# A change to a kernel

A Trainium2 kernel in Tile. Each change is traced through the code before it is run; then its result is given, and at the end why.

## The inputs

From the reference program:

~~~python
kernel_name = 'mk_adj_preln_d2_adj_512_122af1'
def setup_inputs(seed: int = 0):
    np.random.seed(seed)
    _w = jnp.asarray
    def _rec_inputs():
        import jax
        import jax.numpy as jnp
        _gk = jax.random.key(seed)
        x = -0.0002928 + 1 * jax.random.normal(jax.random.fold_in(_gk, 1), (3327, 512), jnp.float32)
        _a = jax.random.bernoulli(jax.random.fold_in(_gk, 2), 0.00480914, (3327, 3327))
        _a = jnp.logical_or(_a, jnp.swapaxes(_a, -1, -2))
        _a = jnp.logical_or(_a, jnp.eye(3327, dtype=bool))
        _af = _a.astype(jnp.float32)
        _af = _af * jax.random.uniform(jax.random.fold_in(_gk, 3), (3327, 3327), jnp.float32, 0.05, 5.41998)
        adj = _af
        return x, adj
    x, adj = _rec_inputs()
    def _L0_gnn_setup():
        import jax, jax.numpy as jnp
        import numpy as np
        N = 8192
        D = 512
        key = jax.random.key(seed)
        ks = jax.random.split(key, 6)
        s = 1.0 / np.sqrt(D)
        return {'x': jax.random.normal(ks[0], (N, D), jnp.float32), 'spatial_encoding': jax.random.normal(ks[1], (N, N), jnp.float32), 'edge_encoding': jax.random.normal(ks[2], (N, N), jnp.float32), 'Wq': jax.random.normal(ks[3], (D, D), jnp.float32) * s, 'bq': jnp.zeros((D,), jnp.float32), 'Wk': jax.random.normal(ks[4], (D, D), jnp.float32) * s, 'bk': jnp.zeros((D,), jnp.float32), 'Wv': jax.random.normal(ks[5], (D, D), jnp.float32) * s, 'bv': jnp.zeros((D,), jnp.float32)}
    _L0_gnn_all = _L0_gnn_setup()
    _L0_gnn_in = {k: v for k, v in _L0_gnn_all.items() if k in ('Wq', 'bq', 'Wk', 'bk', 'Wv', 'bv', )}
    del _L0_gnn_all
    def _L1_gnn_setup():
        import jax, jax.numpy as jnp
        import numpy as np
        N = 4096
        D_IN = 512
        D_OUT = 512
        key = jax.random.key(seed)
        k1, k2, k3 = jax.random.split(key, 3)
        X = jax.random.normal(k1, (N, D_IN), dtype=jnp.float32)
        A = jax.random.uniform(k2, (N, N), dtype=jnp.float32)
        W = jax.random.normal(k3, (D_OUT, D_IN), dtype=jnp.float32) * (1.0 / np.sqrt(D_IN))
        return {'X': X, 'A': A, 'W': W}
    _L1_gnn_all = _L1_gnn_setup()
    _L1_gnn_in = {k: v for k, v in _L1_gnn_all.items() if k in ('W', )}
    del _L1_gnn_all
    return {
        "x": x,
        "adj": adj,
        "L0_gnn_Wq": _L0_gnn_in["Wq"],
        "L0_gnn_bq": _L0_gnn_in["bq"],
        "L0_gnn_Wk": _L0_gnn_in["Wk"],
        "L0_gnn_bk": _L0_gnn_in["bk"],
        "L0_gnn_Wv": _L0_gnn_in["Wv"],
        "L0_gnn_bv": _L0_gnn_in["bv"],
        "L1_gnn_W": _L1_gnn_in["W"],
    }
~~~

## The kernel

This version passes the check below. Parts that the changes do not touch are left out, as marked.

~~~python
import itertools
import math
from contextlib import ExitStack, contextmanager
import concourse.bass as bass
import concourse.tile as tile
from concourse import mybir
from concourse.masks import make_identity
from concourse._compat import with_exitstack
F32 = mybir.dt.float32
AF = mybir.ActivationFunctionType
ALU = mybir.AluOpType
AX = mybir.AxisListType
P = 128
# ... lines 14 to 17 left out
ORDER = ("p5", "p1", "p6", "p7", "p2", "p3", "p4")
# ... lines 19 to 21 left out
HALF = 13
PAIRS = 6
STRIPS = (0, 14)
HT = (7, 6)
H = tuple(n * P for n in HT)
# ... lines 27 to 41 left out
):
    nc = tc.nc
    N = out.shape[0]
    NP, D = x.shape
    DC = D // P
    NT = NP // P
    scale = 1.0 / math.sqrt(D)
    E = D // 2
# ... lines 50 to 55 left out
    arena = ctx.enter_context(tc.tile_pool(name="arena", bufs=1))
    banks = ctx.enter_context(tc.tile_pool(name="banks", bufs=1, space=bass.MemoryType.PSUM))
    def large(k, shape, name):
        return arena.tile(shape, F32, name=name, tag=f"large{k}")
    def mid(k, shape, name):
        return arena.tile(shape, F32, name=name, tag=f"mid{k}")
    def half(k, shape, name):
        return arena.tile(shape, F32, name=name, tag=f"half{k}")
    def bank(k, name):
        return banks.tile([P, BW], F32, name=name, tag=f"bank{k}")
    def ring(*slots):
        turn = itertools.cycle(slots)
        def take(shape, name):
            kind, k = next(turn)
            return kind(k, shape, name)
        return take
    @contextmanager
    def in_order(*engines):
        traced = nc.cur_bb.bb.instructions
        before = traced[-1]
        yield
        begin = next(k for k in reversed(range(len(traced))) if traced[k] is before) + 1
# ... lines 78 to 85 left out
    const = ctx.enter_context(tc.tile_pool(name="const", bufs=1))
    dram = ctx.enter_context(tc.tile_pool(name="dram", bufs=1, space=bass.MemoryType.DRAM))
    small = ctx.enter_context(tc.tile_pool(name="small", bufs=4))
    ident = const.tile([P, P], F32, name="ident")
    make_identity(nc, ident)
    mhalf = const.tile([P, 1], F32, name="mhalf")
    nc.vector.memset(mhalf, -0.5)
    ones = const.tile([P, 1], F32, name="ones")
    nc.vector.memset(ones, 1.0)
    pad = const.tile([P, 1], F32, name="pad")
    nc.vector.memset(pad, 0.0)
    if N < NP:
        nc.gpsimd.affine_select(pad, pad, pattern=[[0, 1]], compare_op=ALU.is_gt, fill=-1000.0,
                                base=N - (NT - 1) * P, channel_multiplier=-1)
    padding = const.tile([P, 1], F32, name="padding")
    nc.vector.tensor_scalar(padding, pad, -1e-3, None, op0=ALU.mult)
    bq_sb = const.tile([P, DC], F32, name="bq_sb")
    nc.sync.dma_start(bq_sb, bq)
    tot = const.tile([P, NT], F32, name="tot")
    E_AT = {"A12": 0, "A22": 1, "A11": 2, "S1": 3, "S3": 4, "S2": 5, "S4": 6}
    qd = dram.tile([P, DC, NP], F32, name="qd")
# ... lines 107 to 119 stand in the diff
        yield nc.vector.tensor_sub(b[6], b[1], b[3])
        yield nc.vector.tensor_sub(b[7], b[2], b[5])
    def diagonal(a, r0, c0):
        lo, hi = max(r0, c0), min(r0 + P, c0 + a.shape[-1])
        return (slice(lo - c0, hi - c0), ident[:, lo - r0 : hi - r0]) if lo < hi else None
    def norm(src):
        st = small.tile([P, 6], F32, name="st")
        nc.vector.bn_stats(st, src)
        mv = small.tile([P, 2], F32, name="mv")
        nc.vector.bn_aggr(mv, st)
        ve = small.tile([P, 1], F32, name="ve")
        nc.vector.tensor_scalar(ve, mv[:, 1:2], EPS, None, op0=ALU.add)
        rstd = small.tile([P, 1], F32, name="rstd")
        nc.gpsimd.tensor_tensor(rstd, ve, mhalf, op=ALU.pow)
        def bias():
            nb = small.tile([P, 1], F32, name="nb")
            nc.vector.scalar_tensor_tensor(nb, mv[:, 0:1], -1.0, rstd, op0=ALU.mult, op1=ALU.mult)
            return nb
        return rstd, bias
    PACKS = ((0, 4), (4, 3), (7, 3), (10, 3))
    TURN = (1, 2, 0, 3)
    A = {"m1": 0, "p2": 1, "p4": 2, "p5": 3, "p6": 4, "p7": 5, "p3": 6}
    B = {"m1": 0, "p2": 2, "p3": 3, "p5": 4, "p6": 5, "p7": 6, "p4": 7}
    hp = [large(k, [P, 7, 2, n * P], f"hp{k}") for k, (_, n) in enumerate(PACKS)]
    def h_of(t, product, c):
        k = next(k for k, (a, n) in enumerate(PACKS) if a <= t < a + n)
        o = (t - PACKS[k][0]) * P
        return hp[k][:, A[product], c, o : o + P]
    def psum_ring(*ks):
        turn = itertools.cycle(ks)
        return lambda name: bank(next(turn), name)
    x_bank, y_bank, z_bank, tp_bank = psum_ring(0, 1), psum_ring(2, 3), psum_ring(4, 5), psum_ring(6, 7)
    class Chain:
        before = None
        def __init__(self, product, first, more, last):
            X, Y, Z = x_bank("X"), y_bank("Y"), z_bank("Z")
            product(Y, "m1", True)
            first(0, Y, -1)
            product(Z, "p5", True)
            first(3, Z, -1)
            product(X, "p2", True)
            more(0, X)
            product(Y, "p6", False)
            first(1, Y, -1)
            Chain.finish()
            product(Z, "p3", False)
            more(1, Z)
            product(Y, "p7", False)
            more(3, Y)
            def rest():
                product(Y, "p4", False)
                first(2, Y, 1)
                last()
            Chain.before = rest
        @staticmethod
        def finish():
# ... lines 176 to 178 left out
    x_ring = ring(*((mid, k) for k in range(10, 15)), (half, 13), (half, 14))
    n_ring = ring(*((mid, k) for k in range(4)))
    def load_x(i, queue=nc.sync):
        xt = x_ring([P, D], "xt")
        queue.dma_start(xt, x[i * P : (i + 1) * P])
        return xt
    order = [(k, t + y * HALF) for k in TURN for t in range(PACKS[k][0], sum(PACKS[k])) for y in range(2)]
    first = {i: load_x(i, nc.scalar) for _, i in order[:6]}
    def blocks(slots, name):
        return [b[:, k] for b in (half(j, [P, 2, 2, E], name) for j in slots) for k in range(2)]
    w_q, w_k = ([half(k, [P, 2, D], name) for k in slots] for name, slots in (("wq", (0, 1)), ("wk", (2, 3))))
# ... lines 190 to 195 stand in the diff
    for c in range(DC):
        for r in range(DC):
            nc.tensor.matmul(ps[r], w_q[c // 2][:, c % 2, r * P : (r + 1) * P], w_k[c // 2][:, c % 2],
                             start=c == 0, stop=c == DC - 1)
    for r in range(DC):
        for z in range(2):
            nc.scalar.mul(M[2 * (r // 2) + z][:, r % 2], ps[r][:, z * E : (z + 1) * E], scale)
    pu = bank(4, "pu")
# ... lines 204 to 207 left out
    nc.vector.tensor_scalar(u, pu[:, :DC], scale, None, op0=ALU.mult)
    for _ in four_differences(M):
        pass
    nc.scalar.mul(M[0], M[0], -1.0)
    def h_transposed(k):
        a, n = PACKS[k]
        for _, i in (o for o in order if o[0] == k):
            xt = first.pop(i) if i in first else load_x(i)
            rstd, bias = norm(xt)
            ht = n_ring([P, D], "ht")
            nc.scalar.activation(ht, xt, AF.Relu, bias=bias(), scale=rstd)
            nc.gpsimd.dma_start(rowd[0][i], ht)
            pt = tp_bank("tp").rearrange("p (c e) -> p c e", c=DC)
            for c in range(DC):
                nc.tensor.transpose(pt[:, c], ht[:, c * P : (c + 1) * P], ident)
            w = slice((i % HALF - a) * P, (i % HALF - a + 1) * P)
            if i < HALF:
                nc.scalar.copy(hp[k][:, 0:2, :, w], pt.rearrange("p (a c) e -> p a c e", a=2))
            else:
# ... lines 227 to 232 stand in the diff
        a, n = PACKS[k]
        w = n * P
        qs = [half(8 + j, [P, 2, BW], "qs") for j in range(4)]
        def chain(o):
            def product(ps, name, start):
                for c in range(2):
                    nc.tensor.matmul(ps[:, :w], M[B[name]][:, c, o * P : (o + 1) * P], hp[k][:, A[name], c],
                                     start=start and c == 0, stop=c == 1, skip_group_check=True)
            def first(j, ps, sign):
                d = 2 * (j % 2) + o
                nc.scalar.activation(qs[j][:, o, :w], ps[:, :w], AF.Identity, bias=u[:, d : d + 1], scale=float(sign))
            def more(j, ps):
                nc.vector.tensor_add(qs[j][:, o, :w], qs[j][:, o, :w], ps[:, :w])
            def last():
                if o == 1:
                    for j in range(4):
                        y, z = divmod(j, 2)
                        i = (y * HALF + a) * P
                        nc.gpsimd.dma_start(qd[:, 2 * z : 2 * z + 2, i : i + w], qs[j][:, :, :w])
            Chain(product, first, more, last)
        for o in range(2):
            chain(o)
    h_transposed(TURN[0])
    for k, then in itertools.zip_longest(TURN, TURN[1:]):
        if then is not None:
            h_transposed(then)
        project_q(k)
    groups = [(1, 0), (0, 0), (0, 1), (1, 1)]
    g_rings = ring(*((mid, k) for k in range(4))), ring(*((mid, k) for k in range(4, 8)))
    o_ring = ring((mid, 8), (mid, 9))
    e_ring = ring((mid, 10), (mid, 11))
    acc_ring = ring((mid, 13), (mid, 14))
    q_slots = ((0, 14, 1, 2, 3, 4, 5, 6), (7, 14, 8, 9, 10, 11, 12, 13))
    def queries(n):
        s, q = groups[n]
        wd = Q[s]
        qt = [half(k, [P, 2, Q[0]], "qt")[:, :, :wd] for k in q_slots[n % 2][:4]]
# ... lines 270 to 274 left out
    def more_queries(n, qt):
        wd = Q[groups[n][0]]
        qt += [half(k, [P, 2, Q[0]], "qt")[:, :, :wd] for k in q_slots[n % 2][4:]]
        for _ in four_differences(qt):
            yield
        nc.scalar.mul(qt[0], qt[0], -1.0)
        yield
    def adjacency(s, q, t):
        wd, c = Q[s], q * Q[s]
        g = [take([P, 2, Q[0]], f"g{k}")[:, :, :wd] for k, take in enumerate(g_rings)]
        for k in range(2):
            r0, c0 = (k * HALF + t) * P, STRIPS[s] * P
            src = adjT[r0 : r0 + P, c0 : c0 + 2 * H[s]].rearrange("p (y w) -> p y w", y=2)
            nc.sync.dma_start(g[k], src[:, :, c : c + wd])
        return g
    class Pair:
        def __init__(self, n, t):
            self.n, self.t = n, t
            self.s, self.q = groups[n]
            self.wd, self.c = Q[self.s], self.q * Q[self.s]
            self.g = adjacency(self.s, self.q, t)
        def to(self, dst):
# ... lines 297 to 310 left out
        def multiply(self, qt):
            wd, g = self.wd, self.g
            a = [g[0][:, 0], g[0][:, 1], g[1][:, 0], g[1][:, 1]]
            def product(ps, name, start):
                for k in range(2):
                    nc.tensor.matmul(ps[:, :wd], h_of(self.t, name, k), qt[B[name]][:, k], start=start and k == 0,
                                     stop=k == 1, skip_group_check=True)
            def first(n, ps, sign):
                nc.vector.scalar_tensor_tensor(a[n], a[n], 2.0, ps[:, :wd], op0=ALU.mult,
                                               op1=ALU.add if sign > 0 else ALU.subtract)
                if n == 2:
                    nc.scalar.activation(g[1], g[1], AF.Exp, **({"bias": pad} if self.t == HALF - 1 else {}))
                    nc.gpsimd.dma_start(self.to(pd)[:, 0:2], g[1])
                beside[{0: 0, 3: 1, 1: 3, 2: 4}[n]]()
            def more(n, ps):
                nc.vector.tensor_add(a[n], a[n], ps[:, :wd])
                if n == 1:
                    nc.scalar.activation(g[0], g[0], AF.Exp)
                beside[{0: 2, 1: 5, 3: 6}[n]]()
            Chain(product, first, more, lambda: None)
# ... lines 331 to 344 left out
        def gather(self, m):
            if self.t == 0 and m == 0:
                Pair.acc = acc_ring([P, 2, Q[0]], "acc")[:, :, : self.wd]
            acc, new = Pair.acc, self.last if m else self.g[0][:, 1]
            if self.t == 0:
                nc.scalar.copy(acc[:, m], new)
            else:
                nc.vector.tensor_add(acc[:, m], acc[:, m], new)
# ... lines 353 to 366 left out
    steps = [(n, t) for n in range(len(groups)) for t in range(HALF)]
# ... lines 368 to 370 left out
    def beside_of(k):
# ... lines 372 to 374 left out
        def difference():
            if k < len(steps) and steps[k][1] >= 6:
                next(more_of, None)
# ... lines 378 to 387 left out
    for _ in more_queries(0, coming):
# ... lines 389 to 394 left out
    with in_order(*(e.engine for e in (nc.vector, nc.tensor, nc.gpsimd, nc.sync))):
        for k, (n, t) in enumerate(steps):
# ... lines 397 to 403 left out
            pairs[k].multiply(qt)
        k = len(steps)
        beside = beside_of(k)
        for what in beside[:2]:
            what()
        Chain.finish()
        for what in (*beside[5:], *beside_of(k + 1)[:2]):
            what()
    def totals():
        for m in range(2):
            pairs[len(steps_of_scores) - 1].total(m, bank(ROLE["p8"], "tot"))
        nc.sync.dma_start(tot, totd[0].rearrange("(i p) -> p i", p=P))
    steps_of_scores = steps
    ROLE = {"p1": 0, "p6": 2, "p7": 4, "p5": 6, "p2": 7, "p3": 1, "p4": 5, "p8": 3}
    def seven():
        return {r: bank(ROLE[r], r) for r in ("p1", "p6", "p7", "p5", "p2", "p3", "p4")}
    verdict = []
    def judge():
        if N < NP:
            other = small.tile([P, 1], F32, name="other")
            nc.vector.tensor_sub(other, tot[:, NT - 2 : NT - 1], tot[:, NT - 1 :])
            nc.vector.scalar_tensor_tensor(tot[:, NT - 1 :], other, padding, tot[:, NT - 1 :], op0=ALU.mult, op1=ALU.add)
        within = small.tile([P, NT], F32, name="within")
        nc.vector.tensor_scalar(within, tot, SMALL, None, op0=ALU.is_ge)
        good = small.tile([P, NT], F32, name="good")
        nc.vector.scalar_tensor_tensor(good, tot, LARGE, within, op0=ALU.is_le, op1=ALU.mult)
# ... lines 430 to 432 left out
        ps = bank(ROLE["p8"], "p8")
        nc.tensor.matmul(ps[:1, :NT], ones, good, start=True, stop=True)
        for k in range(2):
            nc.tensor.transpose(ps[:1, (k + 1) * P : (k + 2) * P], most[:, k : k + 1], ident)
        verdict.append(ps)
    def judged():
        ps, one = verdict[0], small.tile([1, 4], F32, name="one")
        nc.vector.reduce_sum(one[:, 0:1], ps[:1, :NT], axis=AX.X)
        nc.vector.tensor_reduce(one[:, 1:2], ps[:1, P : 2 * P], axis=AX.X, op=ALU.max)
        nc.vector.tensor_reduce(one[:, 2:3], ps[:1, 2 * P : 3 * P], axis=AX.X, op=ALU.min)
        nc.vector.scalar_tensor_tensor(one[:, 3:4], one[:, 2:3], RATIO, one[:, 1:2], op0=ALU.mult, op1=ALU.is_ge)
        nc.vector.scalar_tensor_tensor(one[:, 3:4], one[:, 0:1], NT * P - 0.5, one[:, 3:4], op0=ALU.is_ge, op1=ALU.mult)
# ... lines 445 to 473 stand in the diff
            n = PACKS[k][1]
            parts[k] = large(k, [P, n, 4, Q[0]], f"part{k}")
        return parts[k][:, j]
    def turns(*views):
        turn = itertools.cycle(views)
        return lambda: view(*next(turn))
# ... lines 480 to 486 stand in the diff
        free = [f.rearrange("p a w -> p (a w)") for f in free] + [mid(k, [P, H[0]], f"ct{k}") for k in range(10)]
        for s in range(2):
# ... lines 489 to 497 stand in the diff
    out_last = ring((half, 12), (half, 13), *spare[2:], (half, 14))
    def left(g, s, what, t):
        js = [HALF - 1] if t is None else [t, t + PAIRS]
        a = a_ring().rearrange("p a w -> p (a w)")[:, : len(js) * H[s]].rearrange("p (k w) -> p k w", k=len(js))
        for k, j in enumerate(js):
            if g == 0:
                nc.sync.dma_start(a[:, k], pd[s][j][:, E_AT[what], :])
                continue
            if what in SUMS:
                nc.sync.dma_start(a[:, k], sumd[s][j][:, SUMS.index(what), :])
                continue
            y, z = int(what[1]) - 1, int(what[2]) - 1
# ... lines 510 to 515 left out
    class Right:
        def __init__(self, g, r, t):
            self.g, self.r = g, r
            self.its = (HALF - 1,) if t is None else (t, t + PAIRS)
            self.n = len(self.its)
            self.t2 = t2d[g][PAIRS if t is None else t]
        def rows(self, dst, h, z):
            for k, i in enumerate(self.its):
                src = rowd[self.g][h * HALF + i]
                nc.sync.dma_start(dst[:, k], src if z is None else src[:, z * E : (z + 1) * E])
        def load(self):
            n, r = self.n, self.r
            self.b = b_ring([P, 8, P], "b")
            self.own = self.b[:, 0 : 2 * n].rearrange("p (k z) e -> p k (z e)", k=n)
            if r in ("p5", "p6"):
                self.two = r_ring([P, 2, D], "rows")[:, :n]
                self.rows(self.two, 0, None)
            if r in ("p7", "p4"):
                self.one = r_ring([P, 2, E], "rows")[:, :n]
                if r == "p7":
                    self.rows(self.one, 1, 1)
                else:
                    nc.sync.dma_start(self.one, self.t2[:, 0 : 2 * n].rearrange("p (k z) e -> p k (z e)", k=n))
            if r != "p5":
                self.rows(self.own, *{"p1": (0, 0), "p6": (1, 1), "p7": (0, 1), "p2": (1, 0), "p3": (1, 1), "p4": (1, 0)}[r])
        def make(self):
            own, r = self.own, self.r
            if r == "p5":
                nc.vector.tensor_sub(own, self.two[:, :, 0:E], self.two[:, :, E:D])
            if r == "p6":
                nc.vector.tensor_add(own, own, self.two[:, :, 0:E])
                nc.vector.tensor_sub(own, own, self.two[:, :, E:D])
                nc.gpsimd.dma_start(self.t2[:, 0 : 2 * self.n], self.b[:, 0 : 2 * self.n])
            if r in ("p7", "p4"):
                nc.vector.tensor_sub(own, own, self.one)
            if self.n == 2:
                for _ in four_differences([self.b[:, k] for k in range(8)]):
                    pass
    class Step:
        def __init__(self, g, r, s, t, right):
            self.g, self.r, self.s, self.t, self.right = g, r, s, t, right
        def load(self):
            self.a = left(self.g, self.s, A_OF[self.r], self.t)
        def sums(self):
# ... lines 560 to 580 stand in the diff
            return [ct[y][2 * z + k] for k in range(2)]
        place = {"p5": (1, 1), "p1": (0, 0)}.get(r)
        if place:
            to = region(*place)
        else:
            to = [cts["to"][k][:, :hw] for k in range(2)]
        p = {k: v[:, :qw] for k, v in ps.items()}
        lo, hi = slice(0, qw), slice(qw, hw)
        r11, r12, r21, r22 = region(0, 0), region(0, 1), region(1, 0), region(1, 1)
        def settle(w):
            for k in range(2):
                if r == "p6":
                    nc.vector.tensor_sub(r12[k][:, w], to[k][:, w], r11[k][:, w])
                elif r == "p7":
                    nc.vector.tensor_add(r21[k][:, w], to[k][:, w], r12[k][:, w])
                    nc.vector.tensor_sub(r12[k][:, w], r22[k][:, w], r12[k][:, w])
                    nc.vector.tensor_sub(r22[k][:, w], r21[k][:, w], r22[k][:, w])
                elif not place:
                    into = {"p2": r11, "p3": r12, "p4": r21}[r]
                    nc.vector.tensor_add(into[k][:, w], into[k][:, w], to[k][:, w])
        c11, c12, c21, c22 = to[0][:, lo], to[1][:, lo], to[0][:, hi], to[1][:, hi]
        nc.scalar.copy(c11, p["p1"])
        nc.vector.tensor_sub(c22, p["p6"], c11)
        nc.vector.tensor_add(c21, c22, p["p7"])
        nc.vector.tensor_sub(c12, c22, p["p5"])
        nc.vector.tensor_sub(c22, c21, p["p5"])
        nc.vector.tensor_add(c11, c11, p["p2"])
        nc.vector.tensor_sub(c12, p["p3"], c12)
        if r == "p4" and s == 1:
            settle(lo)
        nc.vector.tensor_add(c21, c21, p["p4"])
        nc.vector.tensor_add(c22, c22, p["p8"])
        return lambda: settle(hi if r == "p4" and s == 1 else slice(0, hw))
    def where(i):
        s = int(i >= STRIPS[1])
        return (s, *divmod(i - STRIPS[s], HT[s]))
    class Job:
        def __init__(self, k, s, j):
            self.k, self.s, self.j = k, s, j
        def load(self):
            s, j, w = self.s, self.j, H[self.s]
            self.a, self.b = (job_ring([P, H[0]], "job")[:, :w] for _ in range(2))
            r0, c0 = (self.k * HALF + j) * P, STRIPS[s] * P
            nc.sync.dma_start(self.a, sumd[s][j][:, 1 + self.k])
            nc.sync.dma_start(self.b, adjT[r0 : r0 + P, c0 : c0 + w])
            self.d = diagonal(self.b, r0, c0)
        def make(self):
            nc.vector.tensor_add(self.a, self.a, self.b)
# ... lines 629 to 660 stand in the diff
        xrs[i] = (xr_ring if spot is None else xr_last)([P, D], "xr")
        nc.scalar.dma_start(xrs[i][:, c0:c1], x1d[i][:, c0:c1])
    def finish(i, z=(0, 1), spot=None):
        s, y, k = where(i)
        n = min(P, N - i * P)
        c0, c1 = z[0] * E, (z[-1] + 1) * E
        xr = xrs[i]
        pt = bank(ROLE["p8"] if spot is None else spot, "pt")
        for d in range(c0 // P, c1 // P):
            nc.tensor.transpose(pt[:, d * P : (d + 1) * P], cts[s][y][d][:, k * P : (k + 1) * P], ident)
        o = (out_ring if spot is None else out_last)([P, D], "r")
        nc.scalar.activation(o[:, c0:c1], pt[:, c0:c1], AF.Relu, scale=sd[:, i : i + 1])
        nc.vector.tensor_add(o[:, c0:c1], o[:, c0:c1], xr[:, c0:c1])
        store(out[i * P : i * P + n, c0:c1], o[:n, c0:c1], n)
    every = (*range(PAIRS), None)
    rights = {(g, r, t): Right(g, r, t) for g in range(3) for r in ORDER for t in every}
    steps = [Step(g, r, s, t, rights[g, r, t]) for g in range(3) for r in ORDER for s in range(2) for t in every]
    between = {}
    def number_of(g, r, s, t):
        return ((g * len(ORDER) + r) * 2 + s) * len(every) + t
    def at(k, what, *args):
        between.setdefault(k, []).append((what, args))
    early = []
    for g in range(3):
        for n, r in enumerate(ORDER):
            for t, e in enumerate(every):
                k = number_of(g, n, 0, t)
                rh = rights[g, r, e]
                lead, make = (3, 2) if g and n == 0 else (5, 3)
                for what, when in ((rh.load, k - lead), (rh.make, k - make)):
                    if when < 0:
                        early.append(what)
                    else:
                        at(when, what)
    jobs = [Job(k, s, j) for k in range(2) for s in range(2) for j in range(HALF)]
    k0, k1 = number_of(0, 0, 1, 0), number_of(1, 5, 0, 0) - 4
    for n, job in enumerate(jobs):
# ... lines 698 to 737 stand in the diff
        if k + 3 < len(steps):
            steps[k + 3].load()
        if step.t == 0:
            banks_of.update(seven())
        if not cts:
# ... lines 743 to 756 stand in the diff
            run(k)
    for k in range(last, len(steps)):
        run(k)
    for i in range(20, NT):
        finish_load(i, (0,), True)
    for n, i in enumerate(range(20, NT)):
        finish(i, (0,), (0, 2, 4, 6, 7, 1)[n])
@with_exitstack
def general_kernel(
    ctx: ExitStack,
    tc: tile.TileContext,
    x: bass.AP,
    adj: bass.AP,
    adjT: bass.AP,
    wq: bass.AP,
    wk: bass.AP,
    wvT: bass.AP,
    bq: bass.AP,
    bv: bass.AP,
    w1T: bass.AP,
    out: bass.AP,
):
    nc = tc.nc
    N, D = x.shape
    DC = D // P
    NT = (N + P - 1) // P
    NB = (N + BW - 1) // BW
    TB = BW // P
    scale = 1.0 / math.sqrt(D)
    def rows(i):
        return min(P, N - i * P)
    def width(b):
        return min(BW, N - b * BW)
    def tiles_of(b):
        return range(b * TB, min(NT, (b + 1) * TB))
# ... lines 792 to 794 left out
    def load(dst, src, n):
        for a, z in pieces(n):
            nc.sync.dma_start(dst[a:z], src[a:z])
    def store(dst, src, n):
        for a, z in pieces(n):
            nc.gpsimd.dma_start(dst[a:z], src[a:z])
    const = ctx.enter_context(tc.tile_pool(name="const", bufs=1))
    held = ctx.enter_context(tc.tile_pool(name="held", bufs=1))
    work = ctx.enter_context(tc.tile_pool(name="work", bufs=2))
    psum = ctx.enter_context(tc.tile_pool(name="psum", bufs=2, space=bass.MemoryType.PSUM))
    dram = ctx.enter_context(tc.tile_pool(name="dram", bufs=1, space=bass.MemoryType.DRAM))
# ... lines 806 to 813 left out
    def h1(i):
        b, t = divmod(i, TB)
        return qh[b][: rows(i), :, t * P : (t + 1) * P]
    x1d = [dram.tile([rows(i), D], F32, name=f"x1d{i}") for i in range(NT)]
    def layernorm(dst, src, n):
# ... lines 819 to 824 left out
        rstd = work.tile([P, 1], F32, name="rstd")
        nc.gpsimd.tensor_tensor(rstd[:n], ve[:n], mhalf[:n], op=ALU.pow)
        nc.vector.tensor_scalar(dst, src, mv[:n, 0:1], rstd[:n], op0=ALU.subtract, op1=ALU.mult)
    with tc.tile_pool(name="kv", bufs=1) as kv:
        hT = [kv.tile([P, DC, width(b)], F32, name=f"hT{b}") for b in range(NB)]
        v = [kv.tile([P, D], F32, name=f"v{i}") for i in range(NT)]
        with tc.tile_pool(name="proj", bufs=1) as proj:
            def load_x(i):
                xt = proj.tile([P, D], F32, name="xt", bufs=4)
# ... lines 834 to 842 left out
            bv_sb = proj.tile([P, D], F32, name="bv_sb")
# ... lines 844 to 859 left out
            def h_transposed(b):
                for i in tiles_of(b):
                    n, t = rows(i), i % TB
                    xt = first[i] if b == 0 else load_x(i)
# ... lines 864 to 893 left out
        S = {}
        def scores(i):
# ... lines 896 to 904 left out
            xt = work.tile([P, D], F32, name="xr")
# ... lines 906 to 916 left out
            sums = work.tile([P, NB], F32, name="sums")
# ... lines 918 to 923 left out
            rs = work.tile([P, 1], F32, name="rs")
# ... lines 925 to 940 left out
        def attend(i):
            n = rows(i)
            _, xt, rs = S[i]
            ps = psum.tile([P, D], F32, name="av")
            sb = transposed(i, 0)
            for c in range(NB):
                now = sb
                if c + 1 < NB:
                    sb = transposed(i, c + 1)
                for k, j in enumerate(tiles_of(c)):
                    m = rows(j)
                    nc.tensor.matmul(ps[:n], now[:m, k, :n], v[j][:m], start=j == 0, stop=j == NT - 1)
            nc.vector.scalar_tensor_tensor(xt[:n], ps[:n], rs[:n], xt[:n], op0=ALU.mult, op1=ALU.add)
            store(x1d[i], xt[:n], n)
            y = work.tile([P, D], F32, name="y", bufs=1)
            layernorm(y[:n], xt[:n], n)
            nc.scalar.activation(h1(i), y[:n].rearrange("p (c e) -> p c e", c=DC), AF.Relu)
            del S[i]
# ... lines 959 to 964 left out
    with tc.tile_pool(name="conv", bufs=1) as conv:
        w1 = conv.tile([P, DC, D], F32, name="w1")
        nc.sync.dma_start(w1, w1T.rearrange("(c p) o -> p c o", p=P))
        ts = [conv.tile([P, D], F32, name=f"ts{i}") for i in range(NT)]
        dg = [conv.tile([P, 1], F32, name=f"dg{i}") for i in range(NT)]
        sd = [conv.tile([P, 1], F32, name=f"sd{i}") for i in range(NT)]
# ... lines 971 to 984 left out
        def temp(b, axt):
            for i in tiles_of(b):
                n, t = rows(i), i % TB
                ps = psum.tile([P, D], F32, name="av")
                for d in range(DC):
                    nc.tensor.matmul(ps[:n], axt[:, d, t * P : t * P + n], w1[:, d, :],
                                     start=d == 0, stop=d == DC - 1)
                nc.vector.tensor_scalar(ts[i][:n], ps[:n], sd[i][:n], None, op0=ALU.mult)
        waiting = None
        for b in range(NB):
            wd = width(b)
            acc = [psum.tile([P, BW], F32, name="mm", bufs=4) for _ in range(DC)]
            for j in range(NT):
# ... lines 998 to 1002 left out
                if j == 1 and waiting:
                    temp(*waiting)
# ... lines 1005 to 1009 left out
        for b in range(NB):
            its = tiles_of(b)
# ... lines 1012 to 1017 left out
            for j in range(NT):
# ... lines 1019 to 1024 left out
                if j == 1 and waiting:
                    temp(*waiting)
# ... lines 1027 to 1033 left out
def kernel(x, adj, L0_gnn_Wq, L0_gnn_bq, L0_gnn_Wk, L0_gnn_bk, L0_gnn_Wv, L0_gnn_bv, L1_gnn_W):
# ... lines 1035 to 1061 left out
    args, arrays = [], {}
    for name, a in ins.items():
        arrays[f"in_{name}_dram"] = a
        args.append(nc.dram_tensor(f"in_{name}_dram", a.shape, mybir.dt.from_np(a.dtype), kind="ExternalInput").ap())
    out = nc.dram_tensor("out_dram", x.shape, F32, kind="ExternalOutput").ap()
    with tile.TileContext(nc) as tc:
        with tc.tile_pool(name="flag", bufs=1) as flag:
# ... lines 1069 to 1075 left out
~~~

## The check

Each version is built for the chip and then run in the instruction-level simulator with its race detector on. The run must end, and the outputs must be finite and agree with the reference within bounds. A version can fail by a data race, a semaphore race, a deadlock, NaN or inf, wrong values, a read of memory that it has not written, or a refusal by the build. The simulator fills memory that was never written with NaN and refuses most reads of bytes that still belong to an earlier tile. Tile gives a tile its slot at its first write; tiles of one tag take their slots in the order in which the code first writes them, while other ready work may be reordered; a deadlock over slots is found when the kernel is built. The race detector takes semaphore waits and drains, with what follows from them, as order. Queue order serves between TensorE's matmuls and transposes, except in the row-tile case below; on another engine it does not order a compute instruction's write after an earlier compute instruction's read, whatever the distance. It also counts as data races, when nothing orders them, two engines on one PSUM bank and 32-partition quadrant, reads included; two matmuls from different row tiles of one tiling mode into one bank and quadrant; and two Pool instructions in which different Q7 cores both read or both write the same 16 partitions, the cores being counted from each operand's start partition. A wait on an engine's compute instruction covers its earlier compute instructions. Most reads of SBUF or PSUM bytes last written under another tensor's name are refused, padding included.

## Change 1, to the kernel above

~~~diff
--- before.py
+++ after.py
@@ -107,13 +107,14 @@
     pd = [[dram.tile([P, len(E_AT), H[s]], F32, name=f"p{s}_{t}") for t in range(HALF)] for s in range(2)]
     sumd = [[dram.tile([P, len(SUMS), H[s]], F32, name=f"sum{s}_{t}") for t in range(HALF)] for s in range(2)]
     totd = dram.tile([1, NP], F32, name="totd")
+    xbd = [dram.tile([P, D], F32, name=f"xb{i}") for i in range(NT)]
     x1d = [dram.tile([P, D], F32, name=f"x1d{i}") for i in range(NT)]
     rowd = [[dram.tile([P, D], F32, name=f"row{g}_{i}") for i in range(NT)] for g in range(3)]
     t2d = [[dram.tile([P, 4, P], F32, name=f"t2{g}_{t}") for t in range(PAIRS + 1)] for g in range(3)]
     def four_sums(o, g):
-        nc.vector.tensor_add(o[:, 0:2], g[:, 0:4:3], g[:, 1:2].to_broadcast([P, 2, g.shape[-1]]))
-        nc.vector.tensor_add(o[:, 2], o[:, 1], g[:, 0])
-        nc.vector.tensor_add(o[:, 3], o[:, 2], g[:, 2])
+        yield nc.vector.tensor_add(o[:, 0:2], g[:, 0:4:3], g[:, 1:2].to_broadcast([P, 2, g.shape[-1]]))
+        yield nc.vector.tensor_add(o[:, 2], o[:, 1], g[:, 0])
+        yield nc.vector.tensor_add(o[:, 3], o[:, 2], g[:, 2])
     def four_differences(b):
         yield nc.vector.tensor_sub(b[4], b[0], b[1])
         yield nc.vector.tensor_add(b[5], b[3], b[4])
@@ -190,6 +191,8 @@
     for c in range(DC):
         for w, src in ((w_q, wq), (w_k, wk)):
             nc.sync.dma_start(w[c // 2][:, c % 2], src[c * P : (c + 1) * P])
+    bv_sb = half(12, [P, D], "bv_sb")
+    nc.scalar.dma_start(bv_sb, bass.AP(tensor=bv.tensor, offset=bv.offset, ap=[[0, P], [1, D]]))
     M = blocks(range(4, 8), "M")
     u = const.tile([P, DC], F32, name="u")
     ps = [bank(k, "mm") for k in range(DC)]
@@ -227,6 +230,8 @@
                 nc.scalar.copy(hp[k][:, 2, :, w], pt[:, 2:4])
                 nc.vector.tensor_add(hp[k][:, 3, :, w], hp[k][:, 2, :, w], pt[:, 0:2])
                 nc.vector.tensor_add(hp[k][:, 5, :, w], hp[k][:, 0, :, w], pt[:, 0:2])
+            nc.vector.tensor_add(xt, xt, bv_sb)
+            nc.gpsimd.dma_start(xbd[i], xt)
         nc.vector.tensor_add(hp[k][:, 4], hp[k][:, 3], hp[k][:, 0])
         nc.vector.tensor_add(hp[k][:, 6], hp[k][:, 1], hp[k][:, 4])
     def project_q(k):
@@ -445,29 +450,36 @@
         nc.vector.tensor_scalar(bad, one[:, 3:4], 0.5, None, op0=ALU.is_lt)
     sd = const.tile([P, NT], F32, name="sd")
     rs = const.tile([P, NT], F32, name="rs")
+    nsd = const.tile([P, NT], F32, name="nsd")
+    nrs = const.tile([P, NT], F32, name="nrs")
+    W = []
     def weights(src):
-        w = [half(k, [P, 2, D], "w") for k in (12, 13)]
-        for c in range(DC):
-            nc.sync.dma_start(w[c // 2][:, c % 2], src[c * P : (c + 1) * P])
-        return [w[c // 2][:, c % 2] for c in range(DC)]
+        if not W:
+            W.extend(blocks((7, 12, 13, 14), "w")[k] for k in (0, 7, 1, 2, 3, 4, 5, 6))
+        for z in range(2):
+            for y in range(2):
+                block = src[z * E : (z + 1) * E, y * E : (y + 1) * E]
+                nc.sync.dma_start(W[2 * z + y], block.rearrange("(c p) e -> p c e", p=P))
+        differences.append(four_differences(W))
+    differences = []
+    def difference():
+        next(differences[-1])
+    def turn_sign():
+        nc.scalar.mul(W[0], W[0], -1.0)
     mh = const.tile([P, NT], F32, name="mh")
     nc.vector.memset(mh, -0.5)
     dg = const.tile([P, NT], F32, name="dg")
-    bvs = []
     def prepare():
-        wv_w1.append(weights(wvT))
-        bvs.append(half(11, [P, D], "bv_sb"))
-        nc.sync.dma_start(bvs[0], bass.AP(tensor=bv.tensor, offset=bv.offset, ap=[[0, P], [1, D]]))
+        weights(wvT)
         LD = adjT.shape[1]
         with nc.allow_non_contiguous_dma(reason="the diagonal, once"):
             nc.sync.dma_start(dg, bass.AP(tensor=adjT.tensor, offset=adjT.offset, ap=[[LD + 1, P], [P * (LD + 1), NT]]))
     def prepared():
         nc.vector.reciprocal(rs, tot)
+        nc.vector.tensor_scalar(nrs, rs, -1.0, None, op0=ALU.mult)
         nc.vector.tensor_scalar(dg, dg, 1.0, None, op0=ALU.add)
         nc.gpsimd.tensor_tensor(sd, dg, mh, op=ALU.pow)
-    wv_w1 = []
-    def other_weights():
-        wv_w1.append(weights(w1T))
+        nc.scalar.mul(nsd, sd, -1.0)
     parts = {}
     def view(k, j):
         if k not in parts:
@@ -480,7 +492,7 @@
     a_ring = turns((0, 0), (0, 1), (0, 2), (0, 3), (1, 0))
     o_ring3 = turns((1, 1), (1, 2), (2, 0))
     b_ring = ring(*((half, k) for k in (0, 1, 2, 3, 8, 9, 10)))
-    r_ring = ring(*((half, k) for k in (4, 5, 6, 7)))
+    r_ring = ring(*((half, k) for k in (4, 5, 6)))
     cts = {}
     def set_up():
         free = [view(k, j)[:, 2 * m : 2 * m + 2] for k, j in ((2, 2), (3, 0), (3, 1), (3, 2)) for m in range(2)]
@@ -489,9 +501,8 @@
             cts[s] = [[free.pop()[:, : H[s]] for d in range(DC)] for y in range(2)]
         cts["to"] = [free.pop() for k in range(2)]
     spare = [(mid, k) for k in range(10, 15)]
-    job_ring = ring(*spare[2:], (half, 14))
-    h_ring = ring(*spare[:2])
-    ts_ring = ring(*spare[:3])
+    job_ring = ring(*spare[1:])
+    ts_ring = ring(*spare)
     xr_ring = ring(*spare[:3], (half, 14))
     out_ring = ring((half, 12), (half, 13), *spare[3:])
     xr_last = ring(*((half, k) for k in (4, 5, 6, 7)), (mid, 10), (mid, 11))
@@ -560,21 +571,21 @@
             if self.t is None:
                 return
             self.o = o_ring3()[:, :, : Q[self.s]]
-            four_sums(self.o, self.a.rearrange("p k y w -> p (k y) w"))
+            yield from four_sums(self.o, self.a.rearrange("p k y w -> p (k y) w"))
         def multiply(self, ps):
             a, b, w = self.a, self.right.b, Q[self.s]
             if self.t is None:
                 for k, (y, z) in enumerate(((0, 0), (0, 1), (1, 0), (1, 1))):
-                    nc.tensor.matmul(ps[("p2", "p3", "p4", "p8")[k]][:, :w], b[:, z], a[:, 0, y],
-                                     start=k == 3, stop=True)
+                    yield nc.tensor.matmul(ps[("p2", "p3", "p4", "p8")[k]][:, :w], b[:, z], a[:, 0, y],
+                                           start=k == 3, stop=True)
                 return
             o = self.o
             for r, i, m in (
                 ("p1", 0, a[:, 0, 0]), ("p6", 5, o[:, 2]), ("p7", 6, o[:, 0]), ("p5", 4, o[:, 1]),
                 ("p2", 2, a[:, 1, 0]), ("p3", 3, o[:, 3]), ("p4", 7, a[:, 1, 1]),
             ):
-                nc.tensor.matmul(ps[r][:, :w], b[:, i], m, start=self.t == 0,
-                                 stop=self.t == PAIRS - 1 and r in ("p1", "p5", "p6", "p7"))
+                yield nc.tensor.matmul(ps[r][:, :w], b[:, i], m, start=self.t == 0,
+                                       stop=self.t == PAIRS - 1 and r in ("p1", "p5", "p6", "p7"))
     def gather(ct, r, s, ps):
         hw, qw = H[s], Q[s]
         def region(y, z):
@@ -629,32 +640,65 @@
             if self.d:
                 nc.vector.tensor_add(self.a[:, self.d[0]], self.a[:, self.d[0]], self.d[1])
             nc.gpsimd.dma_start(sumd[self.s][self.j][:, 2 + self.k], self.a)
-    def times_weights(i, w):
-        s, y, k = where(i)
-        ps = bank(ROLE["p8"], "p8")
-        for d in range(DC):
-            nc.tensor.matmul(ps, cts[s][y][d][:, k * P : (k + 1) * P], w[d], start=d == 0, stop=d == DC - 1)
-        return ps
-    xts = {}
-    def attend_load(i):
-        xts[i] = view(2, 1).rearrange("p a w -> p (a w)")[:, len(xts) % 3 * D :][:, :D]
-        nc.scalar.dma_start(xts[i], x[i * P : (i + 1) * P])
-    def attend(i):
-        xt, ps = xts[i], times_weights(i, wv_w1[0])
-        nc.vector.scalar_tensor_tensor(xt, ps, rs[:, i : i + 1], xt, op0=ALU.mult, op1=ALU.add)
-        nc.vector.tensor_add(xt, xt, bvs[0])
-        nc.gpsimd.dma_start(x1d[i], xt)
-        normed[i] = norm(xt)
-    def attended(i):
-        h1 = h_ring([P, D], "h1")
-        nc.scalar.activation(h1, xts[i], AF.Relu, bias=normed[i][1](), scale=normed[i][0])
-        nc.gpsimd.dma_start(rowd[1][i], h1)
-    normed = {}
-    def temp(i):
-        ps = times_weights(i, wv_w1[1])
-        ts = ts_ring([P, D], "ts")
-        nc.scalar.mul(ts, ps, sd[:, i : i + 1])
-        nc.gpsimd.dma_start(rowd[2][i], ts)
+    PARTS = (("m1", 0, True, 0, -1), ("p2", 1, True, 0, 1), ("p6", 0, False, 1, -1), ("p5", 1, True, 3, -1),
+             ("p7", 0, False, 3, 1), ("p3", 1, False, 1, 1), ("p4", 0, False, 2, 1))
+    class Weighted:
+        def __init__(self, *its):
+            self.its = its
+        def sums(self):
+            a11, a12, a21, a22 = self.blocks = [
+                [cts[s][y][2 * z + c][:, k * P : (k + 1) * P] for c in range(2)]
+                for s, y, k in map(where, self.its) for z in range(2)
+            ]
+            self.o = half(11, [P, 4, 2, P], "rows")
+            for k, x, y in ((1, a21, a22), (2, None, a11), (0, a11, a21), (3, None, a12)):
+                for c in range(2):
+                    nc.vector.tensor_add(self.o[:, k, c], self.o[:, {2: 1, 3: 2}[k], c] if x is None else x[c], y[c])
+        def start(self):
+            self.ps = bank(ROLE["p8"], "pw").rearrange("p (k e) -> p k e", k=2)
+        def multiply(self, j):
+            name, k, new, _, _ = PARTS[j]
+            left = {"m1": 0, "p2": 1, "p4": 3}.get(name)
+            for c in range(2):
+                a = self.o[:, {"p7": 0, "p5": 1, "p6": 2, "p3": 3}[name], c] if left is None else self.blocks[left][c]
+                nc.tensor.matmul(self.ps[:, k], a, W[B[name]][:, c], start=new and c == 0, stop=c == 1,
+                                 skip_group_check=True)
+        def part(self, j):
+            _, k, _, n, sign = PARTS[j]
+            i = self.its[n // 2]
+            return self.to[n // 2][:, n % 2 * E : (n % 2 + 1) * E], slice(i, i + 1), self.ps[:, k], sign
+    class Attended(Weighted):
+        places = itertools.cycle(((0, 1), (2, 3)))
+        def load(self):
+            v = view(2, 1).rearrange("p a w -> p (a w)")
+            places = [*(v[:, n * D : (n + 1) * D] for n in range(3)), W[1].rearrange("p a e -> p (a e)")]
+            self.to = [places[n] for n in next(Attended.places)]
+            for i, xt in zip(self.its, self.to):
+                nc.scalar.dma_start(xt, xbd[i])
+        def read(self, j):
+            to, i, ps, sign = self.part(j)
+            nc.vector.scalar_tensor_tensor(to, ps, (rs if sign > 0 else nrs)[:, i], to, op0=ALU.mult, op1=ALU.add)
+        def close(self):
+            for i, xt in zip(self.its, self.to):
+                nc.gpsimd.dma_start(x1d[i], xt)
+        def norm(self, k):
+            self.normed = getattr(self, "normed", []) + [norm(self.to[k])]
+        def then(self):
+            for i, xt, (rstd, bias) in zip(self.its, self.to, self.normed):
+                nc.scalar.activation(xt, xt, AF.Relu, bias=bias(), scale=rstd)
+                nc.gpsimd.dma_start(rowd[1][i], xt)
+    class Temp(Weighted):
+        def load(self):
+            self.to = [ts_ring([P, D], "ts") for _ in self.its]
+        def read(self, j):
+            to, i, ps, sign = self.part(j)
+            if j in (0, 2, 3, 6):
+                nc.scalar.mul(to, ps, (sd if sign > 0 else nsd)[:, i])
+            else:
+                nc.vector.scalar_tensor_tensor(to, ps, sd[:, i], to, op0=ALU.mult, op1=ALU.add)
+        def close(self):
+            for i, ts in zip(self.its, self.to):
+                nc.gpsimd.dma_start(rowd[2][i], ts)
     xrs = {}
     def finish_load(i, z=(0, 1), spot=None):
         c0, c1 = z[0] * E, (z[-1] + 1) * E
@@ -698,40 +742,52 @@
         k = k0 + n * (k1 - k0) // len(jobs)
         at(k, job.load)
         at(k + 2, job.make)
-    def rows(g, k, i, *z):
+    weighted = {}
+    def rows(k, i, *z):
+        at(k - 1, finish_load, i, *z)
+        at(k, finish, i, *z)
+    def pair(g, k, *its):
+        w = weighted[k] = (Attended, Temp)[g](*its)
+        at(k - 1, w.load)
+        at(k - 1, w.sums)
         if g == 0:
-            at(k - 1, attend_load, i)
-            at(k, attend, i)
-            at(k + 1, attended, i)
-        elif g == 1:
-            at(k, temp, i)
-        else:
-            at(k - 1, finish_load, i, *z)
-            at(k, finish, i, *z)
-    for g in range(3):
-        for t, i in {2: 0, 3: 1, 4: 2, 5: 3}.items():
-            rows(g, number_of(g, 5, 1, t), i)
-        for t, i in enumerate((4, 5, 6, 14, 15, 16)):
-            rows(g, number_of(g, 6, 0, t), i)
-        for t, its in {1: (7,), 2: (8, 9), 3: (10,), 4: (11, 12), 5: (13,)}.items():
-            for i in its:
-                rows(g, number_of(g, 6, 1, t), i)
-        if g < 2:
-            for k, i in enumerate((*range(20, 26), *range(17, 20))):
-                rows(g, number_of(g + 1, 0, 0, 0) + 2 * k, i)
+            at(k + 1, w.norm, 0)
+            at(k + 1, w.norm, 1)
+            at(k + 1, w.then)
+    for g in range(2):
+        for (n, r, s, t), its in {
+            (0, 5, 1, 2): (0, 1), (0, 5, 1, 4): (2, 3),
+            (0, 6, 0, 1): (4, 5), (0, 6, 0, 3): (6, 14), (0, 6, 0, 5): (15, 16),
+            (0, 6, 1, 2): (7, 8), (0, 6, 1, 3): (9, 10), (0, 6, 1, 5): (11, 12),
+            (1, 0, 0, 2): (13, 19), (1, 0, 0, 4): (20, 21),
+            (1, 0, 1, 1): (22, 23), (1, 0, 1, 3): (24, 25), (1, 0, 1, 5): (17, 18),
+        }.items():
+            pair(g, number_of(g + n, r, s, t), *its)
+    for t, i in {2: 0, 3: 1, 4: 2, 5: 3}.items():
+        rows(number_of(2, 5, 1, t), i)
+    for t, i in enumerate((4, 5, 6, 14, 15, 16)):
+        rows(number_of(2, 6, 0, t), i)
+    for t, its in {1: (7,), 2: (8, 9), 3: (10,), 4: (11, 12), 5: (13,)}.items():
+        for i in its:
+            rows(number_of(2, 6, 1, t), i)
     for t, i in enumerate((17, 18, 19)):
-        rows(2, number_of(2, 6, 1, t), i)
+        rows(number_of(2, 6, 1, t), i)
     for t, i in enumerate(range(20, NT)):
-        rows(2, number_of(2, 4, 0, t), i, (1,))
+        rows(number_of(2, 4, 0, t), i, (1,))
     for k, what in ((1, totals), (2, prepare), (6, prepared), (8, judge), (9, judged)):
         at(k, what)
-    at(number_of(1, 1, 0, 4), other_weights)
+    at(number_of(1, 1, 0, 4), weights, w1T)
+    for k in (number_of(0, 1, 0, 0), number_of(1, 2, 0, 0)):
+        for n in range(4):
+            at(k + n, difference)
+        at(k + 4, turn_sign)
     for k in range(3):
         steps[k].load()
     for what in early:
         what()
     for k in range(2):
-        steps[k].sums()
+        for _ in steps[k].sums():
+            pass
     banks_of = {}
     def run(k):
         step = steps[k]
@@ -743,14 +799,33 @@
             set_up()
         if step.t is None:
             banks_of["p8"] = bank(ROLE["p8"], "p8")
-        step.multiply(banks_of)
-        rest = gather(cts[step.s], step.r, step.s, banks_of) if step.t is None else None
-        if k + 2 < len(steps):
-            steps[k + 2].sums()
-        if rest:
-            rest()
-        for what, args in between.get(k, ()):
-            what(*args)
+        w = weighted.get(k)
+        sums = steps[k + 2].sums() if k + 2 < len(steps) else iter(())
+        others = between.get(k, ())
+        if w is None:
+            for _ in step.multiply(banks_of):
+                pass
+            rest = gather(cts[step.s], step.r, step.s, banks_of) if step.t is None else None
+            for _ in sums:
+                pass
+            if rest:
+                rest()
+            for what, args in others:
+                what(*args)
+            return
+        w.start()
+        done, n = 0, 3 + len(others)
+        for j, _ in enumerate(step.multiply(banks_of)):
+            w.multiply(j)
+            w.read(j)
+            while done < (j + 1) * n // len(PARTS):
+                if done < 3:
+                    next(sums, None)
+                else:
+                    what, args = others[done - 3]
+                    what(*args)
+                done += 1
+        w.close()
     last = number_of(2, 6, 1, 0)
     with in_order(*(e.engine for e in (nc.vector, nc.tensor, nc.gpsimd, nc.scalar, nc.sync))):
         for k in range(last):
~~~

### Trace

**Step 1, hunks in order.**
- New DRAM tiles `xbd`. `four_sums` becomes a generator of 3 yields.
- `bv_sb` moves to tag `half12`, loaded early on the scalar queue.
- `h_transposed` adds `bv_sb` to `xt` in place and stores `xbd[i]`.
- New `nsd`, `nrs`. `W` is eight [P,2,E] blocks on halves 7, 12, 13, 14, with `difference` and `turn_sign`.
- `r_ring` loses half 7. `job_ring` and `ts_ring` are reshuffled over mids 10–14, and `h_ring` goes.
- `sums` and `multiply` become generators.
- `times_weights`, `attend` and `temp` become `Weighted`, `Attended`, `Temp`: half 11 for `o`, and bank 3 (`ROLE["p8"]`) split in two halves of 256 columns.
- The schedule becomes `pair`. `run` interleaves weighted products with the step's own.

**Step 2, generators.** Does any instruction get lost? `four_sums` runs its add before each yield, and `run` calls `next(sums, None)` for `done` = 0, 1, 2, so all three adds are issued. With t not None, `step.multiply` yields 7 times, equal to `len(PARTS)`, and at j=6 the bound is 7*n//7 = n, so every other item also runs. Weighted keys have t from 1 to 5, never index 6. Unweighted steps exhaust both generators.

**Step 3, `xbd` and `bv_sb`.** `xt` is read by `bn_stats` and the activation before `nc.vector.tensor_add(xt, xt, bv_sb)`; those are tracked accesses. `bv_sb` is written by its DMA before the first `h_transposed`. Half 12 is next taken by `qt` through `q_slots[1]`, traced after all projections. `xbd[i]` is written for all 26 tiles and read much later. This closes with `nc.gpsimd.dma_start(xbd[i], xt)`.

**Step 4, W.** Who writes the eight blocks? `weights` loads `W[2*z+y]` = `W[0..3]`, [P,2,256] each from a 256×256 block. Four `difference` calls at steps 14–17 make `W[4..7]`, and `turn_sign` at 18 negates `W[0]`. The first Attended is at number_of(0,5,1,2) = 79. The reload is at 98+14+4 = 116, after the last Attended at 98+12 = 110 and its `then` at 111. The second differences run at 126–129, and Temp begins at 177. `W[1]` serves as a landing place for `xt`: `B` takes 0, 2, 3, 4, 5, 6, 7 and never 1, so after `b[4]` and `b[6]` it is free.

**Step 5, tag half11.** Can one pair's `o` be overtaken by the next, with one buffer? Pairs (7,8) and (9,10) sit at steps 93 and 94, so `sums` of the second is among the others of 93. The others there: job 28's `make` (loaded at 7+84 = 91), then `load`, then `sums`; n = 6. Bounds are 0,1,2,3,4,5,6, so the new `sums` is item 5 and runs at j=6, after product j=5 (`p3`), the last reader of the old `o`; `p4` reads `blocks[3]`. At 191 there are two others, n = 5, bounds 0,1,2,2,3,4,5: again `sums` lands at j=6. No cycle.

**Step 6, ready operands and late overwrites.** Rows 0, 1 need p3 of strip 0, gathered at the end of (5,0); their `sums` is at (5,1,1). Rows 7, 8 need p4 of strip 0, gathered at (6,0,None), with `sums` at (6,1,1). Row 13 is read at (0,0,2) of the next g, before p5's gather at (0,0,None) rewrites region (1,1). Rows 17, 18 are read at (0,1,5), before p1 rewrites region (0,0). Right p5 of g=1 loads rows 3, 9 at step 98; pair (9,10) stored at 95. All in time.

**Step 7, `r_ring` with three slots.** At step j the make for t=j+3 was registered before the load for t=j+5, so at most two rows tiles besides the new one are pending. Three slots hold.

**Step 8, the algebra.** `o[1]`=a21+a22, `o[2]`=that+a11, `o[0]`=a11+a21, `o[3]`=`o[2]`+a12, matching `hp` indices 3, 4, 5, 6. `PARTS` signs repeat Chain's `first(0,Y,-1)`, `first(1,Y,-1)`, `more(3,Y)`, `first(2,Y,1)`. So half 0 of the bank must hold m1, then m1+p6, then m1+p6+p7, then m1+p6+p7+p4. Half 1 holds p2, then p5, then p5+p3.

**Step 9, the flags in one bank.** Chain keeps X, Y, Z in three banks. Here `self.ps = bank(ROLE["p8"], "pw").rearrange("p (k e) -> p k e", k=2)` is one 2 KiB bank: half 0 is bytes 0–1023 and half 1 bytes 1024–2047. What does p2's `start=new and c == 0` do to half 0? The Trainium skill's PSUM page states that a matmul marked first clears the written bits of the whole bank on the quadrants it writes, whichever bytes it covers, and that a later unmarked matmul overwrites where the bit is clear. By hand:
- j=0, m1, half 0: c=0 marked, c=1 adds. Half 0 = m1, bits set. The read of output 0 is right.
- j=1, p2, half 1, marked: all bits of the bank clear, then half 1's are set.
- j=2, p6, half 0, `new` False: c=0 meets clear bits and overwrites m1; c=1 adds. Half 0 = p6, not m1+p6. Output 1 is wrong.
- j=3, p5, half 1, marked: half 0's bits clear again.
- j=4, p7: overwrites; half 0 = p7 only, so output 3 lacks m1+p6.
- j=5, p3: half 1's bits are still set from p5, so p5+p3 is right.
- j=6, p4: adds to p7; output 2 lacks m1+p6.

`skip_group_check=True` silences the check on open groups, so nothing refuses this.

**Step 10, could order save it?** TensorE issues these products in program order, and the DVE or ACT read between them holds the same bank, so the sequence is fixed. Three of four 256-column blocks of every pair lose whole products. Values stay finite: the overwritten data are ordinary products.

**Step 11, remaining legality.** `o` is 4·2·128 = 1024 floats, the size of other half tiles. Scalars `rs[:, i]`, `nrs[:, i]`, `sd[:, i]` are [P,1] and written by `prepared` at step 6. `ts_ring` meets jobs no more after about 166.

**Step 12, weighing.** Slots, readiness and generators close. The shared bank of step 9 fails on every schedule, from the first pair at step 79, in both the attention output and the convolution input. No earlier race or stall appears in the printed lines. Wrong finite values are forecast.

Verdict before the run: it gives wrong values (chance of passing: 7 in 100).

### Result

The version deadlocked.

~~~text
DeadlockException: Deadlock detected!
Tile w_3843 (needed by I-3869, InstDMACopy from kernel.py::462) is waiting for a slot of tag 'half7' of pool 'arena' (bufs=1); all of that tag's slots are held by w_3835.
If the tiles on a line above must be live at the same time, raise bufs= for their tag or give some of them another tag.
  line 1142, in kernel: with tile.TileContext(nc) as tc:
~~~

## Trying a fix

The message says that w_3843 needs a slot of 'half7' while w_3835 holds it. In `weights`, `blocks((7, 12, 13, 14), "w")[k]` stands inside the generator given to `W.extend`, so `blocks` runs eight times and makes 32 tiles. W[0] lies in w_3835, the first call's half7. W[2] comes from the third call, whose first tile is eight later: w_3843. W[0] stays live, so W[2]'s DMA waits for ever. One call of `blocks` supplies all eight views. Step 4 took that for granted. Step 9's fault lies behind it: p2 and p5 start groups in one bank while half 0's group is open. Completing p5 and p3 before m1 starts leaves one open group at a time; m1 then adds to output 0 with a negative sign, which `Temp` must honour.

~~~diff
--- before.py
+++ after.py
@@ -456,5 +456,6 @@
     def weights(src):
         if not W:
-            W.extend(blocks((7, 12, 13, 14), "w")[k] for k in (0, 7, 1, 2, 3, 4, 5, 6))
+            made = blocks((7, 12, 13, 14), "w")
+            W.extend(made[k] for k in (0, 7, 1, 2, 3, 4, 5, 6))
         for z in range(2):
             for y in range(2):
@@ -641,6 +642,6 @@
                 nc.vector.tensor_add(self.a[:, self.d[0]], self.a[:, self.d[0]], self.d[1])
             nc.gpsimd.dma_start(sumd[self.s][self.j][:, 2 + self.k], self.a)
-    PARTS = (("m1", 0, True, 0, -1), ("p2", 1, True, 0, 1), ("p6", 0, False, 1, -1), ("p5", 1, True, 3, -1),
-             ("p7", 0, False, 3, 1), ("p3", 1, False, 1, 1), ("p4", 0, False, 2, 1))
+    PARTS = (("p2", 0, True, 0, 1), ("p5", 1, True, 3, -1), ("p3", 1, False, 1, 1), ("m1", 0, True, 0, -1),
+             ("p6", 0, False, 1, -1), ("p7", 0, False, 3, 1), ("p4", 0, False, 2, 1))
     class Weighted:
         def __init__(self, *its):
@@ -693,8 +694,8 @@
         def read(self, j):
             to, i, ps, sign = self.part(j)
-            if j in (0, 2, 3, 6):
+            if j in (0, 1, 2, 6):
                 nc.scalar.mul(to, ps, (sd if sign > 0 else nsd)[:, i])
             else:
-                nc.vector.scalar_tensor_tensor(to, ps, sd[:, i], to, op0=ALU.mult, op1=ALU.add)
+                nc.vector.scalar_tensor_tensor(to, ps, (sd if sign > 0 else nsd)[:, i], to, op0=ALU.mult, op1=ALU.add)
         def close(self):
             for i, ts in zip(self.its, self.to):
~~~

Four tiles now carry the eight blocks, one per tag, so the wait on half7 is gone. Each marked matmul in bank 3 comes when no other sum there is open: p2; p5+p3; then m1+p6+p7+p4. First writes of outputs 0, 3, 1, 2 fall on j = 0, 1, 2, 6. The last reader of `o` is p7 at j=5, so the half11 count at steps 93 and 191 still holds. A slot or ordering fault hidden by the early stop is the main risk. Chance of passing: 72 in 100.

The patched version passed the check.

The run confirms that both faults are closed for the check; the patched version was not run on a chip. The patch cures the slot deadlock and keeps the whole change. All seven products already shared one bank. The new `PARTS` order and the signs in `Temp` were never tested apart from the first hunk, so the run does not show that the old order gave wrong values.

## Why change 1 failed

By the rules of Python, the element expression of a generator is evaluated anew for each item. With one buffer per tag, the first write of a tile waits for the last use of the earlier tile of its tag. That is a deadlock where this last use must itself come after the waiting write. Here `W[0]` is still to be used by pair products and by the second load, all ordered behind instructions that need `W[2]`. Before the change, `weights` built its list of halves once per call.

On a chip. The build stops while the instructions are being ordered, so no program exists and nothing reaches a chip.

The trace in hindsight. Step 4 failed, after step 1 had already put down "eight [P,2,E] blocks on halves 7, 12, 13, 14". It asked who writes the blocks and never expanded `blocks(...)[k] for k in`. Reading that line beside `def blocks(slots, name)`, whose body calls `half` for each slot, shows the repeated allocation. Step 12's claims that "Slots, readiness and generators close" and that "No earlier race or stall appears in the printed lines" were therefore false.

Step 9 describes a second fault, and its reading of the written bits follows the PSUM page. No version that reached the simulator had the old `PARTS`, so no run tested it. The forecast of wrong finite values ranked the faults wrongly, since a deadlock over slots is met at build, before any value exists.

Step 11's "about 166" is loose: the last job loads at step 160 and is made at 162.

To carry over. When a change allocates tiles inside a comprehension or generator expression, count how often the allocating call runs, and compare the live tiles per tag with `bufs` before tracing values.
